# A change to a kernel

A Trainium2 kernel in raw Bass. Each change is traced through the code before it is run; then its result is given, and at the end why.

## The inputs

From the reference program:

~~~python
kernel_name = 'mk_adaln_d2_jaxref_r8_d1f6f8'
~~~

The reference program's inputs, by name, type and shape:

~~~text
L0_attn_x: float32 [16, 512, 128]
L0_attn_in_proj_w: float32 [128, 512]
L0_attn_conv_w: float32 [4, 1, 256]
L0_attn_conv_b: float32 [256]
L0_attn_x_proj_w: float32 [256, 48]
L0_attn_dt_proj_w: float32 [16, 256]
L0_attn_dt_proj_b: float32 [256]
L0_attn_A_log: float32 [256, 16]
L0_attn_D: float32 [256]
L0_attn_out_proj_w: float32 [256, 128]
L0_ffn_gate_w: float32 [8, 128]
L0_ffn_w1: float32 [8, 128, 512]
L0_ffn_b1: float32 [8, 512]
L0_ffn_w2: float32 [8, 512, 128]
L0_ffn_b2: float32 [8, 128]
L0_c: float32 [16, 128]
L0_wmod: float32 [128, 768]
L1_attn_Wq: float32 [128, 16, 64]
L1_attn_Wk: float32 [128, 16, 64]
L1_attn_Wv: float32 [128, 16, 64]
L1_attn_Wo: float32 [16, 64, 128]
L1_attn_proj: float32 [64, 64]
L1_attn_W1: float32 [128, 512]
L1_attn_b1: float32 [512]
L1_attn_W2: float32 [512, 128]
L1_attn_b2: float32 [128]
L1_attn_ln1_g: float32 [128]
L1_attn_ln1_b: float32 [128]
L1_attn_ln2_g: float32 [128]
L1_attn_ln2_b: float32 [128]
L1_ffn_gate_w: float32 [16, 128]
L1_ffn_w1: float32 [16, 64, 128]
L1_ffn_w2: float32 [16, 128, 64]
L1_ffn_sfc1: float32 [256, 128]
L1_ffn_sfc2: float32 [256, 128]
L1_ffn_sfc3: float32 [128, 256]
L1_c: float32 [16, 128]
L1_wmod: float32 [128, 768]
~~~

## The kernel

This version passes the check below. Parts that the changes do not touch are left out, as marked.

~~~python
from contextlib import ExitStack
import concourse.bass as bass
from concourse import mybir
F32 = mybir.dt.float32
F32R = mybir.dt.float32r
BF16 = mybir.dt.bfloat16
U32 = mybir.dt.uint32
ALU = mybir.AluOpType
ACT = mybir.ActivationFunctionType
AX = mybir.AxisListType
RMAX = bass.bass_isa.ReduceOp.max
P = 128
NB, T, D = 16, 512, 128
J = T // P
# ... lines 15 to 21 left out
FC = FF // P
# ... lines 23 to 28 left out
SC = 256 // P
# ... lines 30 to 36 left out
    at, where = 0, {}
# ... lines 38 to 42 left out
ONCE, ONCE_N = columns([("wmod0", 6 * D), ("wmod1", 6 * D), ("c0", NB), ("c1", NB),
                        ("wkT", HD), ("wqT", HD), ("proj", P)])
ONE, ONE_N = columns([("inw", 2 * DI), ("convw", G * TAPS), ("convb", G), ("xw", G * P), ("dtw", DI),
                      ("dtb", G), ("alog", G * NS), ("dskip", G), ("outw", G * D), ("gate", E0),
                      ("b1", E0 * FC), ("w2", E0 * FF), ("b2", J * D), ("wk", HD)])
TWO, TWO_N = columns([("wq", HD), ("mw1", E1 * HE), ("s1", SC * P), ("s2", SC * P), ("w1", FF),
# ... lines 49 to 54 left out
        self.sem, self.per = sem, per
# ... lines 56 to 59 left out
        self.eng, self.step_of, self.n, self.batch = eng, signal, 0, None
    def begin(self, batch):
        assert self.n in (0, self.step_of.per), (self.n, self.step_of.per)
        self.n, self.batch = 0, batch
    def step(self, ins):
        self.n += 1
        ins.then_inc(self.step_of.sem, 1)
        self.eng.wait_ge(*self.step_of(self.batch, self.n))
class Norm:
    def __init__(self, sb, sig, name, eps, xh=None):
# ... lines 70 to 75 left out
        self.sums, self.stats, self.veps, self.rstd, self.xhat, self.turned, self.out = (
            sig(name + "_" + n, 1) for n in ("sums", "stats", "veps", "rstd", "xhat", "turned", "out"))
def hold(eng, passed):
    eng.sem_inc(passed, 1)
def norm_dve(dve, ln, src, it, passed):
    norm_stats(dve, ln, src, it, passed)
    norm_apply(dve, ln, src, it)
# ... lines 83 to 92 left out
def norm_apply(dve, ln, src, it):
    dve.wait_ge(*ln.rstd(it, 1))
    for j in range(J):
        last = dve.tensor_scalar(ln.xh[:, j, :], src[:, j, :], ln.mv[:, j, 0:1], ln.rs[:, j:j + 1],
                                 ALU.subtract, ALU.mult)
    last.then_inc(ln.xhat.sem, 1)
# ... lines 99 to 104 left out
def norm_pe(pe, ln, ps, ident, it):
    pe.wait_ge(*ln.xhat(it, 1))
    for j in range(J):
        last = pe.transpose(ps[:, j * P:(j + 1) * P], ln.xh[:, j, :], ident)
    last.then_inc(ln.turned.sem, 1)
# ... lines 110 to 113 left out
def mid(ap, n):
    return ap.unsqueeze(1).to_broadcast([ap.shape[0], n, ap.shape[1]])
def inner(ap, m):
    return ap.unsqueeze(2).to_broadcast([ap.shape[0], ap.shape[1], m])
def adaln_depth2(nc, x, keep, once, one, up1, two, pick16, pickd, out):
    ctx = ExitStack()
    with ctx:
# ... lines 121 to 128 left out
        def sig(name, per):
            return Signal(sem(name), per)
        def sbuf(stack):
            def sb(name, shape, dt=F32):
                return stack.enter_context(nc.sbuf_tensor(name, shape, dt))
# ... lines 134 to 136 left out
        gate_rows = nc.dram_tensor("gate_rows", (4, NB, D), F32, kind="Internal").ap()
# ... lines 138 to 143 left out
        ident, iota, wv = (keep_sb[:, KEEP[n][0]:KEEP[n][0] + KEEP[n][1]] for n in ("ident", "iota", "wv"))
        modc = kept("modc", [P, 2, NB, 4])
# ... lines 146 to 150 left out
        banks = [ctx.enter_context(nc.psum_tensor(f"bank{n}", [P, T], F32))[:, :] for n in range(2)]
        pair = ctx.enter_context(nc.psum_tensor("banks23", [P, 2, T], F32))
        banks += [pair[:, n, :] for n in range(2)]
        banks += [ctx.enter_context(nc.psum_tensor(f"bank{n}", [P, T], F32))[:, :] for n in range(4, 8)]
# ... lines 155 to 262 left out
            S = sb("S", [P, T], BF16)
# ... lines 264 to 294 left out
            x2 = sb("x2", [P, J, D])
# ... lines 296 to 370 left out
            def batch_at(s, off):
                if not isinstance(s, int):
                    return s + off if off >= 0 else s - (-off)
                return s + off if 0 <= s + off < NB else None
            def roles(s):
                return tuple(batch_at(s, off) for off in (YES, BEF, NOW, NXT))
# ... lines 377 to 506 left out
                        act.activation(gT[:, :], bank1("gates")[:, 0:P], ACT.Copy).then_inc(gT_ok.sem, 1)
# ... lines 508 to 962 left out
                    def gates(b):
                        dve.wait_ge(*lexp(b, 1))
                        dve.wait_ge(*fsum(b, 0))
                        cB.step(dve.tensor_reduce(esum[:, :], ex[:, :, :], AX.X, ALU.add))
                        cB.step(dve.reciprocal(erec[:, :], esum[:, :]))
                        dve.wait_ge(*gturn(b, 0))
                        dve.tensor_tensor(gp[:, :, 0:E0], oh[:, :, :], inner(erec[:, :], E0),
                                          ALU.mult).then_inc(gw.sem, 1)
# ... lines 971 to 1084 left out
def sweep_two(nc, ctx, sem, sig, sbuf, banks, pair, ident, iota, wv, pq_dram, modc, ones, half, mxrun, nmx, two, pickd,
              gate_rows, x2_dram, h3_dram, kv_dram, out_v):
    with ExitStack() as part:
        sb = sbuf(part)
        two_sb = sb("two_sb", [P, TWO_N])
        def V2(name):
            at, n = TWO[name]
            return two_sb[:, at:at + n]
        b1c, b2r, g1, be1, g2, be2, gatew = (V2(n) for n in ("b1", "b2", "g1", "be1", "g2", "be2", "gate"))
# ... lines 1094 to 1106 left out
        h3 = sb("h3", [P, T])
        h3h = sb("h3h", [P, T], F32R)
        h3l = sb("h3l", [P, T], F32R)
# ... lines 1110 to 1123 left out
        at = sb("at", [P, 2, T])
        aT = sb("aT", [P, 2, T])
        o1T = sb("o1T", [P, T])
# ... lines 1127 to 1133 stand in the diff
        ee = sb("ee", [P, 2, T])
        hE = sb("hE", [P, FC, T])
        t6 = sb("t6", [P, J, D])
        x3 = sb("x3", [P, J, D])
        hT4 = sb("hT4", [P, T])
        h4h = sb("h4h", [P, T], F32R)
        h4l = sb("h4l", [P, T], F32R)
# ... lines 1141 to 1150 left out
        dT = sb("dT", [3 * 32, T], BF16)
        dR = sb("dR", [3 * 32, T])
        dRb = sb("dRb", [3 * 32, T], BF16)
        NX = MC + SC
        th = sb("th", [P, 2, T])
        sl = sb("sl", [P, 2, T])
        hm = sb("hm", [P, NX, T])
        fo = sb("fo", [P, J, D])
# ... lines 1159 to 1166 stand in the diff
         wo_ok, chainC) = (sig(n, p) for n, p in (
             ("sf", 1), ("hsb", 1), ("vsps", 2), ("evs_ok", 2), ("kvps", 2), ("kvb_ok", 1), ("qps", M), ("qd", M), ("qsq", M),
             ("qss", M), ("qu", M), ("qe", M), ("qt", M), ("qT_ok", M), ("num", M), ("rd_ok", M), ("at_ok", M),
             ("att", M), ("aT_ok", M), ("wo_ok", M), ("chainC", 2 * M)))
# ... lines 1171 to 1228 stand in the diff
                sp.dma_start(two_sb[:, :], two).then_inc(w_in, 16)
                sp.dma_start(pick[:, :, :], pickd).then_inc(w_in, 16)
                sp.dma_start(pq[:, :], pq_dram).then_inc(w_in, 16)
                def load_keys(c):
                    sp.wait_ge(*qd(c, 0))
                    sp.dma_start(h3[:, :], h3_dram[c]).then_inc(h3_in.sem, 16)
# ... lines 1235 to 1261 stand in the diff
                act.wait_ge(w_in, 48)
                for first in range(0, SPLIT_N, T):
# ... lines 1264 to 1270 stand in the diff
                    act.activation(h3h[:, :], h3[:, :], ACT.Copy).then_inc(h3_high.sem, 1)
                def square(m, c):
                    act.wait_ge(*qps(c, m + 1))
                    act.wait_ge(*qss(c, m - 1 if m >= 2 else 0))
                    act.activation(qsqb[:, m % 2, :], bankC(f"q{m}")[:, :], ACT.Square).then_inc(qsq.sem, 1)
# ... lines 1276 to 1278 left out
                def keys(c):
                    act.wait_ge(*kv_in(c, 16))
                    act.wait_ge(*kvb_ok(c, 0))
                    act.activation(sfac[:, :], kvl[:, HD + PR:], ACT.Exp, bias=nmx[:, 0:1]).then_inc(sf.sem, 1)
                    for s in range(2):
                        act.wait_ge(*vsps(c, s + 1))
                        act.activation(evs[:, s * T:(s + 1) * T], bankC(f"vs{s}")[:, :], ACT.Copy,
                                       scale=EPS_FEAT).then_inc(evs_ok.sem, 1)
# ... lines 1287 to 1295 left out
                def first_norm(d):
                    act.wait_ge(*L5.turned(d, 1))
                    act.wait_ge(*w2ps(d, 0))
                    act.activation(o1T[:, :], bankD("turn5")[:, :], ACT.Identity, scale=g1, bias=be1)\
                       .then_inc(L5.out.sem, 1)
                    act.wait_ge(*L5.out(d, 1))
                    act.activation(o1h[:, :], o1T[:, :], ACT.Copy).then_inc(o1_high.sem, 1)
# ... lines 1303 to 1327 stand in the diff
                    act.wait_ge(*xps(d, q + 1))
# ... lines 1329 to 1364 stand in the diff
                pool.memset(kvb[:, :, :], 0.0).then_inc(init, 1)
# ... lines 1366 to 1377 stand in the diff
                        norm_pool(pool, L6, half, d, passed)
                        pool.wait_ge(*L6.xhat(d, 1))
# ... lines 1380 to 1401 stand in the diff
                        w = halves("wq", s * T, T)
                    else:
# ... lines 1404 to 1422 stand in the diff
                                             wv[:, pr * P:(pr + 1) * P], start=True, stop=True)
                        last.then_inc(kvps.sem, 1)
                def residual(c):
                    pe.wait_ge(*L5.xhat(c, 0))
# ... lines 1427 to 1434 stand in the diff
                                            uq[:, m % 2, k * P:(k + 1) * P], ident)
                    last.then_inc(qt.sem, 1)
                def numerators(m, c):
                    s = m % 2
                    pe.wait_ge(*qT_ok(c, m + 1))
                    pe.wait_ge(*kvb_ok(c, 1))
                    pe.wait_ge(*at_ok(c, m))
                    for k in range(4):
                        at_k = (k % 2) * 2 * HW
# ... lines 1444 to 1451 stand in the diff
                                            at[:, m % 2, k * P:(k + 1) * P], ident)
                    last.then_inc(att.sem, 1)
                def output(m, c):
                    j, s = divmod(m, 2)
                    pe.wait_ge(*aT_ok(c, m + 1))
                    for k in range(4):
                        last = pe.matmul(banks[4][:, j * D:(j + 1) * D], aT[:, m % 2, k * P:(k + 1) * P],
# ... lines 1459 to 1473 stand in the diff
                            pe.matmul(banks[7][:, j * D:(j + 1) * D], o1T[:, j * P:(j + 1) * P], ident,
                                      start=False, stop=False, skip_group_check=True)
                    pe.wait_ge(*he(d, f + 1))
                    for j in range(J):
                        last = pe.matmul(banks[7][:, j * D:(j + 1) * D], hE[:, f, j * P:(j + 1) * P],
# ... lines 1479 to 1506 stand in the diff
                        pe.wait_ge(*d_mid(d, 1))
# ... lines 1508 to 1575 stand in the diff
                dve.wait_ge(w_in, 48)
                for n, first in enumerate(range(0, SPLIT_N, T)):
                    dve.wait_ge(w_high, n + 1)
                    dve.tensor_tensor(low[:, first:first + T], two_sb[:, first:first + T], high[:, first:first + T].bitcast(F32), ALU.subtract)\
# ... lines 1580 to 1585 left out
                cC, cD = Chain(dve, chainC), Chain(dve, chainD)
                attn = banks[4][:, :].rearrange("p (j d) -> p j d", j=J)
                ffn = banks[7][:, :].rearrange("p (j d) -> p j d", j=J)
                def low_half(low_part, x, high_half, high_ok, low_ok, it):
                    dve.wait_ge(*high_ok(it, 1))
                    dve.tensor_tensor(low_part[:, :], x[:, :], high_half[:, :].bitcast(F32), ALU.subtract)\
                       .then_inc(low_ok.sem, 1)
                def sum_keys(c):
                    dve.wait_ge(*h3_in(c, 16))
                    dve.wait_ge(*hsb(c, 0))
                    dve.tensor_reduce(hsum[:, :], h3[:, :], AX.X, ALU.add).then_inc(hsum_ok.sem, 1)
                    dve.wait_ge(*hsum_ok(c, 1))
                    dve.wait_ge(*vsps(c, 0))
                    dve.tensor_scalar(hsB[:, :], ones[:, :], hsum[:, 0:1], None, ALU.mult).then_inc(hsb.sem, 1)
# ... lines 1600 to 1611 left out
                def keys(c):
# ... lines 1613 to 1630 left out
                def quotient(m, c):
# ... lines 1632 to 1638 left out
                    dve.tensor_tensor(at[:, m % 2, :].rearrange("p (b h k) -> p b h k", b=2, h=4),
                                      heads[:, :, :, 0:DH], rds.unsqueeze(3).to_broadcast([P, 2, 4, DH]),
                                      ALU.mult).then_inc(at_ok.sem, 1)
# ... lines 1642 to 1650 stand in the diff
                def gates(d):
                    lg = bankD("lg")[:, 0:J * E1].rearrange("p (j e) -> p j e", j=J)
                    dve.wait_ge(*lg_ok(d, 1))
# ... lines 1654 to 1674 left out
                    dve.tensor_tensor(disp[:, :, :, 0:E1], oh1[:, :, :].unsqueeze(2).to_broadcast([P, J, 3, E1]),
                                      oh2[:, :, :].unsqueeze(2).to_broadcast([P, J, 3, E1]), ALU.add)\
                       .then_inc(disp_ok.sem, 1)
                def split_dispatch(d):
                    w = bankD("dT")
                    dve.wait_ge(*dT_ok(d, 1))
# ... lines 1681 to 1686 stand in the diff
                    dve.wait_ge(*th_ok(d, q + 1))
                    dve.wait_ge(*hm_ok(d, q - 1 if q >= 2 else 0))
                    dve.scalar_tensor_tensor(sl[:, q % 2, :], th[:, q % 2, :], 1.0, bankD(f"x{q}")[:, :],
                                             ALU.add, ALU.mult).then_inc(sl_ok.sem, 1)
                    dve.wait_ge(*sl_ok(d, q + 1))
                    dve.wait_ge(*yps(d, q + 1))
                    if q == 0:
# ... lines 1694 to 1752 stand in the diff
    import numpy as np
    import concourse.bacc as _bacc
    from concourse.bass_utils import run_bass_kernel_spmd as _run
    A = {k: np.asarray(v) for k, v in inputs.items()}
    def pack(where, width, parts):
        w = np.zeros((P, width), np.float32)
        for name, (first, n) in where.items():
# ... lines 1760 to 1764 left out
    def chunks(a, n):
# ... lines 1766 to 1771 left out
    ident = np.eye(P, dtype=np.float32)
# ... lines 1773 to 1799 left out
    two = pack(TWO, TWO_N, {
# ... lines 1801 to 1803 left out
        "be1": A["L1_attn_ln1_b"][:, None], "g2": np.tile(A["L1_attn_ln2_g"], (P, 1)),
        "be2": np.tile(A["L1_attn_ln2_b"], (P, 1)), "gate": A["L1_ffn_gate_w"].T,
# ... lines 1806 to 1820 left out
~~~

## The check

Each version is built for the chip and then run in the instruction-level simulator with its race detector on. The run must end, and the outputs must be finite and agree with the reference within bounds. A version can fail by a data race, a semaphore race, a deadlock, NaN or inf, wrong values, a read of memory that it has not written, or a refusal by the build. The simulator fills memory that was never written with NaN and refuses most reads of bytes that still belong to an earlier tile.

## Change 1, to the kernel above

~~~diff
--- before.py
+++ after.py
@@ -1127,7 +1127,9 @@
         o1h = sb("o1h", [P, T], F32R)
         o1l = sb("o1l", [P, T], F32R)
         x2 = sb("x2s", [P, J, D])
-        gab = sb("gab", [P, 2, D])
+        gab = sb("gab", [P, D])
+        gab2 = sb("gab2", [P, D])
+        nb1 = sb("nb1", [P, FC])
         gg = sb("gg", [P, D])
         gbe = sb("gbe", [P, D])
         vb = sb("vb", [P, 2, T])
@@ -1159,8 +1161,8 @@
         ob = sb("ob", [P, J, D])
         w_in, init, nmx_ok, passed, w_high, w_low = (
             sem(n) for n in ("w2_in", "init2", "nmx_ok", "passed2", "w_high", "w_low"))
-        h3_in, kv_in, x2_in, gab_in, res_out = (sig(n, 16) for n in ("h3_in", "kv_in", "x2_in", "gab_in", "res_out"))
-        gab_in.per = 32
+        h3_in, kv_in, x2_in, gab_in, gab2_in, res_out = (
+            sig(n, 16) for n in ("h3_in", "kv_in", "x2_in", "gab_in", "gab2_in", "res_out"))
         L5, L6, L7 = (Norm(sb, sig, n, e) for n, e in (("n5", EPS_ENC), ("n6", EPS_ENC), ("n7", EPS_MOD)))
         M = 2 * J
         (sf, hsb, vsps, evs_ok, kvps, kvb_ok, qps, qd, qsq, qss, qu, qe, qt, qT_ok, num, rd_ok, at_ok, att, aT_ok,
@@ -1171,58 +1173,72 @@
         hsum_ok, h3_high, h3_low, o1_high, o1_low, h4_high, h4_low, d_mid, d_rem, d_remb, d_low = (
             sig(n, 1) for n in ("hsum_ok", "h3_high", "h3_low", "o1_high", "o1_low", "h4_high", "h4_low", "d_mid", "d_rem",
                                 "d_remb", "d_low"))
-        (w1ps, vb_ok, ee_ok, em_ok, he, w2ps, gg_ok, t6a, t6b, x3_ok, lg_ok, gidx, gd_ok, gex_ok, disp_ok, dtp, dT_ok,
+        (w1ps, vb_ok, ee_ok, he, w2ps, gg_ok, t6a, t6b, x3_ok, x3_kept, lg_ok, gidx, gd_ok, gex_ok, disp_ok, dtp, dT_ok,
          xps, yps, th_ok, sl_ok, hm_ok, mo, fin, ob_ok, chainD) = (sig(n, p) for n, p in (
-             ("w1ps", FC), ("vb_ok", FC), ("ee_ok", FC), ("em_ok", FC), ("he", FC), ("w2ps", 1), ("gg_ok", 1), ("t6a", 1),
-             ("t6b", 1), ("x3_ok", 1), ("lg_ok", 1), ("gidx", 1), ("gd_ok", 1), ("gex_ok", 1), ("disp_ok", 1),
+             ("w1ps", FC), ("vb_ok", FC), ("ee_ok", FC), ("he", FC), ("w2ps", 1), ("gg_ok", 1), ("t6a", 1),
+             ("t6b", 1), ("x3_ok", 1), ("x3_kept", 1), ("lg_ok", 1), ("gidx", 1), ("gd_ok", 1), ("gex_ok", 1), ("disp_ok", 1),
              ("dtp", 1), ("dT_ok", 1), ("xps", NX), ("yps", NX), ("th_ok", NX), ("sl_ok", NX), ("hm_ok", NX),
              ("mo", 1), ("fin", 1), ("ob_ok", 1), ("chainD", 8)))
-        ringC = [("vs0", evs_ok, 1), ("vs1", evs_ok, 2), ("kv0", kvb_ok, 1), ("kv1", kvb_ok, 1)]
-        for t in range(M + 3):
-            if t < M:
-                ringC += [(f"q{t}", qsq, t + 1), (f"d{t}", qu, t + 1)]
-            if 1 <= t <= M:
-                ringC += [(f"t{t - 1}", qT_ok, t)]
-            if t >= 3:
-                ringC += [(f"a{t - 3}", aT_ok, t - 2)]
-        ringD = [("turn5", L5.out, 1)] + [(f"w{f}", vb_ok, f + 1) for f in range(FC)]
-        ringD += [("turn7", L7.out, 1), ("lg", gidx, 1)]
-        for q in range(NX):
-            if q == SC:
-                ringD += [("dT", d_rem, 1)]
-            ringD += [(f"x{q}", sl_ok, q + 1), (f"y{q}", hm_ok, q + 1)]
-        def make_ring(uses, first, size):
-            place = {name: n for n, (name, _, _) in enumerate(uses)}
+        SLOTS = M + 4
+        ATT, FEED, MOE, KEYS = 0, -1, -2, 1
+        XQ = {q + 1: q for q in range(NX)}
+        DOWN = {7: (0, 1), 8: (2, 3), 9: (4, 5), 10: (6, 7), 11: (8, 9)}
+        WF = {f + 1: f for f in range(FC)}
+        WD = {f + 2: f for f in range(FC)}
+        HALVES, NORM7 = 9, 10
+        def at_slot(slot, lag):
+            return slot - lag if 0 <= slot - lag < M else None
+        orderC, orderD = [], [("turn5", FEED, L5.out, 1), ("lg", MOE, gidx, 1)]
+        for slot in range(SLOTS):
+            if slot < M:
+                orderC += [(f"q{slot}", ATT, qsq, slot + 1), (f"d{slot}", ATT, qu, slot + 1)]
+            if at_slot(slot, 1) is not None:
+                orderC += [(f"t{slot - 1}", ATT, qT_ok, slot)]
+            if at_slot(slot, 3) is not None:
+                orderC += [(f"a{slot - 3}", ATT, aT_ok, slot - 2)]
+            if slot == HALVES:
+                orderC += [("vs0", KEYS, evs_ok, 1), ("vs1", KEYS, evs_ok, 2)]
+            if slot == HALVES + 1:
+                orderC += [("kv0", KEYS, kvb_ok, 1), ("kv1", KEYS, kvb_ok, 1)]
+            if slot == NORM7:
+                orderD += [("turn7", FEED, L7.out, 1)]
+            if slot in XQ:
+                q = XQ[slot]
+                orderD += [(f"x{q}", MOE, sl_ok, q + 1), (f"y{q}", MOE, hm_ok, q + 1)]
+            if slot in WF:
+                orderD += [(f"w{WF[slot]}", FEED, vb_ok, WF[slot] + 1)]
+            if slot == 1:
+                orderD += [("dT", MOE, d_rem, 1)]
+        def batch_at(s, off):
+            if not isinstance(s, int):
+                return s + off if off >= 0 else s - (-off)
+            return s + off if 0 <= s + off < NB else None
+        def make_ring(order, first, size):
+            place = {name: n for n, (name, _, _, _) in enumerate(order)}
             def bank(name):
                 return banks[first + place[name] % size]
-            def free(pe, name, b):
-                n = place[name]
-                if n >= size:
-                    _, done, count = uses[n - size]
-                    pe.wait_ge(*done(b, count))
-                else:
-                    back = max(k for k in range(len(uses)) if k % size == n % size)
-                    _, done, _ = uses[back]
-                    pe.wait_ge(*done(b, 0))
+            def free(pe, name, s):
+                at = place[name]
+                same = [u for n, u in enumerate(order) if n % size == at % size]
+                mine = [u for n, u in enumerate(order) if n % size == at % size and n < at]
+                for back, uses in ((0, mine), (1, same), (2, same)):
+                    for _, off, done, count in reversed(uses):
+                        batch = batch_at(s, off - back)
+                        if batch is not None:
+                            pe.wait_ge(*done(batch, count))
+                            return
             return bank, free
-        bankC, freeC = make_ring(ringC, 0, 2)
-        bankD, freeD = make_ring(ringD, 5, 2)
-        SLOTS = M + 4
-        def at_slot(slot, lag):
-            return slot - lag if 0 <= slot - lag < M else None
-        XQ = {7: (0, 1), 8: (2, 3), 9: (4, 5), 10: (6, 7), 11: (8, 9)}
-        DOWN = {8: (0, 1), 9: (2, 3), 10: (4, 5), 11: (6, 7)}
-        NORM7, GATES, DISPATCH, HALVES = 6, 7, 8, 9
-        WF = {1: (0, 1), 2: (2, 3)}
-        WD = {2: (0, 1), 3: (2, 3)}
+        bankC, freeC = make_ring(orderC, 0, 2)
+        bankD, freeD = make_ring(orderD, 5, 2)
+        def roles(s):
+            return tuple(batch_at(s, off) for off in (ATT, FEED, MOE, KEYS))
         def sweep(eng, step):
-            step(None, None, 0)
-            step(0, None, 1)
-            step(1, 0, 2)
-            with nc.Fori(2, NB - 1, engines=[eng.engine], hint_back_edge=True) as i:
-                step(i, i - 1, i + 1)
-            step(NB - 1, NB - 2, None)
-            step(None, NB - 1, None)
+            for s in range(-1, 3):
+                step(s)
+            with nc.Fori(3, NB - 1, engines=[eng.engine], hint_back_edge=True) as i:
+                step(i)
+            for s in range(NB - 1, NB + 2):
+                step(s)
         with nc.Block() as block:
             @block.sync
             def _(sp):
@@ -1235,27 +1251,33 @@
                     sp.wait_ge(*kvb_ok(c, 0))
                     sp.dma_start(kvl[:, :], kv_dram[c]).then_inc(kv_in.sem, 16)
                 def load_feed(d):
-                    sp.wait_ge(*x3_ok(d, 0))
+                    sp.wait_ge(*gg_ok(d, 0))
+                    sp.dma_start(gab[:, :], gate_rows[2, d].partition_broadcast(P)).then_inc(gab_in.sem, 16)
+                    sp.wait_ge(*x3_kept(d, 0))
+                    sp.wait_ge(*L7.xhat(d, 0))
                     sp.dma_start(x2[:, :, :].rearrange("p j d -> p (j d)"), x2_dram[d]).then_inc(x2_in.sem, 16)
-                    sp.wait_ge(*fin(d, 0))
-                    for k in range(2):
-                        sp.dma_start(gab[:, k, :], gate_rows[2 + k, d].partition_broadcast(P))\
-                          .then_inc(gab_in.sem, 16)
+                def load_gate(e):
+                    sp.wait_ge(*fin(e, 0))
+                    sp.dma_start(gab2[:, :], gate_rows[3, e].partition_broadcast(P)).then_inc(gab2_in.sem, 16)
                 def store(d):
                     sp.wait_ge(*ob_ok(d, 1))
                     sp.dma_start(out_v[d], ob[:, :, :]).then_inc(res_out.sem, 16)
-                load_keys(0)
-                load_keys(1)
-                load_feed(0)
-                load_keys(2)
-                store(0)
-                with sp.Fori(2, NB - 1) as i:
-                    load_feed(i - 1)
-                    load_keys(i + 1)
-                    store(i - 1)
-                for d in (NB - 2, NB - 1):
-                    load_feed(d)
-                    store(d)
+                def step(s):
+                    c, d, e, n = roles(s)
+                    if d is not None:
+                        load_feed(d)
+                    if e is not None:
+                        load_gate(e)
+                    if n is not None:
+                        load_keys(n)
+                    if e is not None:
+                        store(e)
+                for s in range(-1, 3):
+                    step(s)
+                with sp.Fori(3, NB - 1) as i:
+                    step(i)
+                for s in range(NB - 1, NB + 2):
+                    step(s)
                 sp.wait_ge(*res_out(NB, 0))
             @block.scalar
             def _(act):
@@ -1264,7 +1286,7 @@
                     act.activation(high[:, first:first + T], two_sb[:, first:first + T], ACT.Copy).then_inc(w_high, 1)
                 for first in range(0, HD, T):
                     act.activation(pq_high[:, first:first + T], pq[:, first:first + T], ACT.Copy).then_inc(w_high, 1)
-                act.wait_ge(nmx_ok, 1)
+                act.wait_ge(nmx_ok, 2)
                 def key_halves(c):
                     act.wait_ge(*h3_in(c, 16))
                     act.wait_ge(*qd(c, 0))
@@ -1303,25 +1325,30 @@
                 def elu(f, d):
                     act.wait_ge(*w1ps(d, f + 1))
                     act.wait_ge(*he(d, f - 1 if f >= 2 else 0))
-                    act.activation(vb[:, f % 2, :], bankD(f"w{f}")[:, :], ACT.Identity,
-                                   bias=b1c[:, f:f + 1]).then_inc(vb_ok.sem, 1)
-                    act.wait_ge(*em_ok(d, f + 1))
-                    act.activation(ee[:, f % 2, :], ee[:, f % 2, :], ACT.Exp).then_inc(ee_ok.sem, 1)
+                    act.activation(vb[:, f % 2, :], bankD(f"w{f}")[:, :], ACT.Identity, bias=b1c[:, f:f + 1])
+                    act.activation(ee[:, f % 2, :], bankD(f"w{f}")[:, :], ACT.Relu, scale=-1.0,
+                                   bias=nb1[:, f:f + 1]).then_inc(vb_ok.sem, 1)
+                    act.wait_ge(*vb_ok(d, f + 1))
+                    act.activation(ee[:, f % 2, :], ee[:, f % 2, :], ACT.Exp, scale=-1.0).then_inc(ee_ok.sem, 1)
                 def modulate(d):
                     act.wait_ge(*L7.turned(d, 1))
+                    act.wait_ge(*lg_ok(d, 0))
+                    act.activation(hT4[:, :], bankD("turn7")[:, :], ACT.Identity, scale=modc[:, 1, d, 3:4],
+                                   bias=modc[:, 1, d, 2:3]).then_inc(L7.out.sem, 1)
+                def feed_half(d):
+                    act.wait_ge(*L7.out(d, 1))
+                    act.wait_ge(*h4_low(d, 0))
                     act.wait_ge(*xps(d, 0))
                     act.wait_ge(*yps(d, 0))
-                    act.activation(hT4[:, :], bankD("turn7")[:, :], ACT.Identity, scale=modc[:, 1, d, 3:4],
-                                   bias=modc[:, 1, d, 2:3]).then_inc(L7.out.sem, 1)
-                    act.wait_ge(*L7.out(d, 1))
                     act.activation(h4h[:, :], hT4[:, :], ACT.Copy).then_inc(h4_high.sem, 1)
-                def gates(d):
-                    act.wait_ge(*gd_ok(d, 1))
+                def gates(e):
+                    act.wait_ge(*gd_ok(e, 1))
                     act.activation(gex[:, :], gd[:, :], ACT.Exp).then_inc(gex_ok.sem, 1)
-                def keep_dispatch(d):
-                    act.wait_ge(*dtp(d, 1))
-                    act.wait_ge(*yps(d, 0))
+                def keep_dispatch(e):
+                    act.wait_ge(*dtp(e, 1))
+                    act.wait_ge(*yps(e, 0))
                     act.activation(dT[:, :], bankD("dT")[0:96, :], ACT.Copy).then_inc(dT_ok.sem, 1)
+                def round_dispatch(d):
                     act.wait_ge(*d_rem(d, 1))
                     act.activation(dRb[64:96, :], dR[64:96, :], ACT.Copy).then_inc(d_remb.sem, 1)
                 def tanh(q, d):
@@ -1329,36 +1356,37 @@
                     act.wait_ge(*sl_ok(d, q - 1 if q >= 2 else 0))
                     act.activation(th[:, q % 2, :], bankD(f"x{q}")[:, :], ACT.Tanh, scale=0.5)\
                        .then_inc(th_ok.sem, 1)
-                def step(c, d, n):
+                def step(s):
+                    c, d, e, n = roles(s)
                     for slot in range(SLOTS):
-                        chunks = XQ.get(slot, ()) if d is not None else ()
+                        if e is not None and slot == 2:
+                            keep_dispatch(e)
+                        if n is not None and slot == HALVES:
+                            key_halves(n)
                         if c is not None and slot < M:
                             square(slot, c)
                         if d is not None and slot == 0:
                             first_norm(d)
-                        for q in chunks[:1]:
-                            tanh(q, d)
+                        if d is not None and slot == NORM7:
+                            modulate(d)
+                        if d is not None and slot == NORM7 + 1:
+                            feed_half(d)
+                        if e is not None and slot in XQ:
+                            tanh(XQ[slot], e)
                         if c is not None and slot < M:
                             feature(slot, c)
-                        if d is not None and slot == GATES:
-                            gates(d)
-                        if d is not None and slot == DISPATCH:
-                            keep_dispatch(d)
                         if c is not None and at_slot(slot, 1) is not None:
                             keep_features(at_slot(slot, 1), c)
-                        if d is not None:
-                            for f in WF.get(slot, ()):
-                                elu(f, d)
-                            if slot == NORM7:
-                                modulate(d)
-                        for q in chunks[1:]:
-                            tanh(q, d)
+                        if e is not None and slot == 0:
+                            gates(e)
+                        if e is not None and slot == 2:
+                            round_dispatch(e)
                         if c is not None and at_slot(slot, 3) is not None:
                             keep_quotient(at_slot(slot, 3), c)
+                        if d is not None and slot in WF:
+                            elu(WF[slot], d)
                         if n is not None and slot == HALVES:
-                            key_halves(n)
-                    if n is not None:
-                        keys(n)
+                            keys(n)
                 sweep(act, step)
             @block.gpsimd
             def _(pool):
@@ -1366,12 +1394,14 @@
                 pool.memset(disp[:, :, :, :], 0.0).then_inc(init, 1)
                 pool.tensor_scalar(nmx[:, :], mxrun[:, :], -1.0, None, ALU.mult).then_inc(nmx_ok, 1)
                 pool.wait_ge(w_in, 48)
-                def step(c, d, n):
+                pool.tensor_scalar(nb1[:, :], b1c, -1.0, None, ALU.mult).then_inc(nmx_ok, 1)
+                def step(s):
+                    c, d, e, n = roles(s)
                     if d is not None:
-                        pool.wait_ge(*gab_in(d, 32))
+                        pool.wait_ge(*gab_in(d, 16))
                         pool.wait_ge(*x3_ok(d, 0))
-                        pool.tensor_tensor(gg[:, :], g2, gab[:, 0, :], ALU.mult)
-                        pool.tensor_tensor(gbe[:, :], be2, gab[:, 0, :], ALU.mult).then_inc(gg_ok.sem, 1)
+                        pool.tensor_tensor(gg[:, :], g2, gab[:, :], ALU.mult)
+                        pool.tensor_tensor(gbe[:, :], be2, gab[:, :], ALU.mult).then_inc(gg_ok.sem, 1)
                         pool.wait_ge(*gg_ok(d, 1))
                         pool.wait_ge(*x2_in(d, 16))
                         pool.tensor_tensor(x2[:, :, :], x2[:, :, :], mid(gbe[:, :], J), ALU.add).then_inc(t6b.sem, 1)
@@ -1380,22 +1410,25 @@
                         pool.tensor_tensor(t6[:, :, :], L6.xh[:, :, :], mid(gg[:, :], J), ALU.mult).then_inc(t6a.sem, 1)
                         pool.wait_ge(*t6a(d, 1))
                         pool.wait_ge(*t6b(d, 1))
-                        pool.wait_ge(*ob_ok(d, 0))
-                        pool.wait_ge(*L7.xhat(d, 0))
-                        pool.tensor_tensor(x3[:, :, :], x2[:, :, :], t6[:, :, :], ALU.add).then_inc(x3_ok.sem, 1)
+                        pool.tensor_tensor(x2[:, :, :], x2[:, :, :], t6[:, :, :], ALU.add).then_inc(x3_ok.sem, 1)
                         norm_pool(pool, L7, half, d, passed)
                     if c is not None:
                         norm_pool(pool, L5, half, c, passed)
+                    if e is not None:
+                        pool.wait_ge(*fin(e, 1))
+                        pool.wait_ge(*res_out(e, 0))
+                        pool.tensor_tensor(ob[:, :, :], x3[:, :, :], fo[:, :, :], ALU.add).then_inc(ob_ok.sem, 1)
                     if d is not None:
-                        pool.wait_ge(*fin(d, 1))
-                        pool.wait_ge(*res_out(d, 0))
-                        pool.tensor_tensor(ob[:, :, :], x3[:, :, :], fo[:, :, :], ALU.add).then_inc(ob_ok.sem, 1)
+                        pool.wait_ge(*x3_ok(d, 1))
+                        pool.wait_ge(*ob_ok(d, 0))
+                        hold(pool, passed)
+                        pool.tensor_copy(x3[:, :, :], x2[:, :, :]).then_inc(x3_kept.sem, 1)
                 sweep(pool, step)
             @block.tensor
             def _(pe):
                 pe.wait_ge(w_in, 48)
                 pe.wait_ge(w_low, (SPLIT_N + HD) // T)
-                def query(m, c, name):
+                def query(m, c, name, s_at):
                     j, s = divmod(m, 2)
                     done = qps if name == "q" else qd
                     if name == "q":
@@ -1404,19 +1437,19 @@
                         w = pq_high[:, s * T:(s + 1) * T], pq_low[:, s * T:(s + 1) * T]
                     if m == 0:
                         pe.wait_ge(*h3_low(c, 1))
-                    freeC(pe, f"{name}{m}", c)
+                    freeC(pe, f"{name}{m}", s_at)
                     split_product(pe, bankC(f"{name}{m}"), (h3h[:, j * P:(j + 1) * P], h3l[:, j * P:(j + 1) * P]),
                                   w).then_inc(done.sem, 1)
-                def value_sums(c):
+                def value_sums(c, s_at):
                     pe.wait_ge(*hsb(c, 1))
                     for s in range(2):
-                        freeC(pe, f"vs{s}", c)
+                        freeC(pe, f"vs{s}", s_at)
                         pe.matmul(bankC(f"vs{s}")[:, :], hsB[:, :], wv[:, s * T:(s + 1) * T],
                                   start=True, stop=True).then_inc(vsps.sem, 1)
-                def key_values(c):
+                def key_values(c, s_at):
                     pe.wait_ge(*kv_in(c, 16))
                     for s in range(2):
-                        freeC(pe, f"kv{s}", c)
+                        freeC(pe, f"kv{s}", s_at)
                         for r in range(PR // 2):
                             pr = s * (PR // 2) + r
                             last = pe.matmul(bankC(f"kv{s}")[:, r * P:(r + 1) * P], kvl[:, pr * P:(pr + 1) * P],
@@ -1427,8 +1460,8 @@
                     for j in range(J):
                         pe.matmul(banks[4][:, j * D:(j + 1) * D], h3[:, j * P:(j + 1) * P], ident,
                                   start=(j == 0), stop=False, skip_group_check=True)
-                def turn_features(m, c):
-                    freeC(pe, f"t{m}", c)
+                def turn_features(m, c, s_at):
+                    freeC(pe, f"t{m}", s_at)
                     pe.wait_ge(*qe(c, m + 1))
                     for k in range(4):
                         last = pe.transpose(bankC(f"t{m}")[:, k * P:(k + 1) * P],
@@ -1444,8 +1477,8 @@
                         last = pe.matmul(pair[:, k // 2, at_k:at_k + 2 * HW], qT[:, m % 2, k * P:(k + 1) * P],
                                          kvb[:, 4 * s + k, :], start=True, stop=True)
                     last.then_inc(num.sem, 1)
-                def turn_quotient(m, c):
-                    freeC(pe, f"a{m}", c)
+                def turn_quotient(m, c, s_at):
+                    freeC(pe, f"a{m}", s_at)
                     pe.wait_ge(*at_ok(c, m + 1))
                     for k in range(4):
                         last = pe.transpose(bankC(f"a{m}")[:, k * P:(k + 1) * P],
@@ -1459,15 +1492,16 @@
                                          wo[:, 4 * s + k, :], start=False, stop=(s == 1 and k == 3),
                                          skip_group_check=True)
                     last.then_inc(wo_ok.sem, 1)
-                def feed_first(f, d):
+                def feed_first(f, d, s_at):
                     if f == 0:
                         pe.wait_ge(*o1_low(d, 1))
-                    freeD(pe, f"w{f}", d)
+                    freeD(pe, f"w{f}", s_at)
                     split_product(pe, bankD(f"w{f}"), halves("w1", f * P, P), (o1h[:, :], o1l[:, :]))\
                         .then_inc(w1ps.sem, 1)
-                def feed_second(f, d):
+                def feed_second(f, d, moe):
                     if f == 0:
-                        pe.wait_ge(*fin(d, 0))
+                        if moe is not None:
+                            pe.wait_ge(*fin(moe, 0))
                         pe.matmul(banks[7][:, :], ones[0:1, :], b2r[0:1, :], start=True, stop=False,
                                   skip_group_check=True)
                         for j in range(J):
@@ -1479,28 +1513,28 @@
                                          w2[:, f, :], start=False, stop=(f == FC - 1), skip_group_check=True)
                     if f == FC - 1:
                         last.then_inc(w2ps.sem, 1)
-                def logits(d):
-                    freeD(pe, "lg", d)
+                def logits(d, s_at):
+                    freeD(pe, "lg", s_at)
                     pe.wait_ge(*L7.out(d, 1))
                     for j in range(J):
                         last = pe.matmul(bankD("lg")[:, j * E1:(j + 1) * E1], hT4[:, j * P:(j + 1) * P], gatew,
                                          start=True, stop=True)
                     last.then_inc(lg_ok.sem, 1)
-                def turn_dispatch(d):
-                    freeD(pe, "dT", d)
+                def turn_dispatch(d, s_at):
+                    freeD(pe, "dT", s_at)
                     pe.wait_ge(*disp_ok(d, 1))
                     for j in range(J):
                         last = pe.transpose(bankD("dT")[0:96, j * P:(j + 1) * P],
                                             disp[:, j, :, :].rearrange("p k e -> p (k e)"), ident)
                     last.then_inc(dtp.sem, 1)
-                def hidden(q, d):
+                def hidden(q, d, s_at):
                     w = halves("s1", q * P, P) if q < SC else halves("mw1", (q - SC) * P, P)
                     if q == 0:
                         pe.wait_ge(*h4_low(d, 1))
-                    freeD(pe, f"x{q}", d)
+                    freeD(pe, f"x{q}", s_at)
                     split_product(pe, bankD(f"x{q}"), w, (h4h[:, :], h4l[:, :])).then_inc(xps.sem, 1)
-                def factor(q, d):
-                    freeD(pe, f"y{q}", d)
+                def factor(q, d, s_at):
+                    freeD(pe, f"y{q}", s_at)
                     if q < SC:
                         last = split_product(pe, bankD(f"y{q}"), halves("s2", q * P, P), (h4h[:, :], h4l[:, :]))
                     else:
@@ -1508,68 +1542,63 @@
                         pe.wait_ge(*d_low(d, 1))
                         last = pe.matmul(bankD(f"y{q}"), pick[:, q - SC, :], dT[:, :], start=True, stop=True)
                     last.then_inc(yps.sem, 1)
-                def down(q, d):
+                def down(q, d, feed):
                     w = s3w[:, q, :] if q < SC else mw2[:, q - SC, :]
                     if q == 0:
-                        pe.wait_ge(*L6.xhat(d, 1))
+                        if feed is not None:
+                            pe.wait_ge(*L6.xhat(feed, 1))
+                        pe.wait_ge(*fin(d, 0))
                     pe.wait_ge(*hm_ok(d, q + 1))
                     for j in range(J):
                         last = pe.matmul(banks[7][:, j * D:(j + 1) * D], hm[:, q, j * P:(j + 1) * P], w,
                                          start=(q == 0 and j == 0), stop=(q == NX - 1), skip_group_check=True)
                     if q == NX - 1:
                         last.then_inc(mo.sem, 1)
-                def step(c, d, n):
+                def step(s):
+                    c, d, e, n = roles(s)
                     for slot in range(SLOTS):
-                        chunks = XQ.get(slot, ()) if d is not None else ()
                         if c is not None and slot < M:
-                            query(slot, c, "q")
-                        if d is not None and slot == 0:
-                            freeD(pe, "turn5", d)
-                            norm_pe(pe, L5, bankD("turn5"), ident, d)
-                        for q in chunks[:1]:
-                            hidden(q, d)
-                        if c is not None and slot >= M:
+                            query(slot, c, "q", s)
+                        if slot == 0:
+                            if d is not None:
+                                freeD(pe, "turn5", s)
+                                norm_pe(pe, L5, bankD("turn5"), ident, d)
+                            if e is not None:
+                                logits(e, s)
+                        if c is not None and at_slot(slot, 4) is not None:
                             output(at_slot(slot, 4), c)
                         if c is not None and slot < M:
-                            query(slot, c, "d")
+                            query(slot, c, "d", s)
                         if c is not None and slot == 3:
                             residual(c)
-                        if c is not None and 4 <= slot < M:
-                            output(at_slot(slot, 4), c)
-                        if d is not None:
-                            for f in WF.get(slot, ()):
-                                feed_first(f, d)
-                            for q in DOWN.get(slot, ()):
-                                down(q, d)
+                        if d is not None and slot == NORM7:
+                            freeD(pe, "turn7", s)
+                            norm_pe(pe, L7, bankD("turn7"), ident, d)
+                        if e is not None and slot in XQ:
+                            hidden(XQ[slot], e, s)
                         if c is not None and at_slot(slot, 1) is not None:
-                            turn_features(at_slot(slot, 1), c)
-                        if d is not None and slot == NORM7:
-                            freeD(pe, "turn7", d)
-                            norm_pe(pe, L7, bankD("turn7"), ident, d)
-                        for q in chunks[:1]:
-                            factor(q, d)
-                        for q in chunks[1:]:
-                            hidden(q, d)
+                            turn_features(at_slot(slot, 1), c, s)
+                        if e is not None and slot in XQ:
+                            factor(XQ[slot], e, s)
                         if c is not None and at_slot(slot, 2) is not None:
                             numerators(at_slot(slot, 2), c)
-                        for q in chunks[1:]:
-                            factor(q, d)
+                        if c is not None and at_slot(slot, 3) is not None:
+                            turn_quotient(at_slot(slot, 3), c, s)
                         if d is not None:
-                            for f in WD.get(slot, ()):
-                                feed_second(f, d)
-                        if c is not None and at_slot(slot, 3) is not None:
-                            turn_quotient(at_slot(slot, 3), c)
-                        if d is not None:
-                            if slot == NORM7:
-                                logits(d)
-                            if slot == DISPATCH - 1:
-                                turn_dispatch(d)
-                    if n is not None:
-                        value_sums(n)
-                        key_values(n)
-                    if d is not None:
-                        down(NX - 2, d)
-                        down(NX - 1, d)
+                            if slot in WF:
+                                feed_first(WF[slot], d, s)
+                            if slot in WD:
+                                feed_second(WD[slot], d, e)
+                        if e is not None:
+                            if slot == 1:
+                                turn_dispatch(e, s)
+                            for q in DOWN.get(slot, ()):
+                                down(q, e, d)
+                        if n is not None:
+                            if slot == HALVES:
+                                value_sums(n, s)
+                            if slot == HALVES + 1:
+                                key_values(n, s)
                 sweep(pe, step)
             @block.vector
             def _(dve):
@@ -1642,9 +1671,6 @@
                 def elu(f, d):
                     if f == 0:
                         dve.wait_ge(*w2ps(d, 0))
-                    dve.wait_ge(*vb_ok(d, f + 1))
-                    dve.wait_ge(*he(d, f - 1 if f >= 2 else 0))
-                    dve.tensor_scalar(ee[:, f % 2, :], vb[:, f % 2, :], 0.0, None, ALU.min).then_inc(em_ok.sem, 1)
                     dve.wait_ge(*ee_ok(d, f + 1))
                     dve.scalar_tensor_tensor(hE[:, f, :], ee[:, f % 2, :], -1.0, vb[:, f % 2, :],
                                              ALU.add, ALU.max).then_inc(he.sem, 1)
@@ -1681,6 +1707,7 @@
                     dve.tensor_tensor(dT[32:64, :], w[32:64, :], dT[32:64, :], ALU.subtract).then_inc(d_mid.sem, 1)
                     dve.wait_ge(*d_low(d, 0))
                     dve.tensor_tensor(dR[64:96, :], w[64:96, :], dT[64:96, :], ALU.subtract).then_inc(d_rem.sem, 1)
+                def low_dispatch(d):
                     dve.wait_ge(*d_remb(d, 1))
                     dve.tensor_tensor(dT[64:96, :], dR[64:96, :], dRb[64:96, :], ALU.subtract).then_inc(d_low.sem, 1)
                 def silu(q, d):
@@ -1694,59 +1721,62 @@
                         dve.wait_ge(*mo(d, 0))
                     dve.scalar_tensor_tensor(hm[:, q, :], sl[:, q % 2, :], 0.5, bankD(f"y{q}")[:, :],
                                              ALU.mult, ALU.mult).then_inc(hm_ok.sem, 1)
-                def step(c, d, n):
+                def step(s):
+                    c, d, e, n = roles(s)
                     cC.begin(c)
-                    cD.begin(d)
+                    cD.begin(e)
                     for slot in range(SLOTS):
-                        chunks = XQ.get(slot, ()) if d is not None else ()
+                        if e is not None and slot == 2:
+                            split_dispatch(e)
+                        if e is not None and slot == 3:
+                            low_dispatch(e)
+                        if n is not None and slot == HALVES:
+                            dve.wait_ge(*qd(n, 0))
+                            low_half(h3l, h3, h3h, h3_high, h3_low, n)
+                            sum_keys(n)
                         if c is not None and slot < M:
                             exponent(slot, c)
                         if d is not None and slot == 0:
                             dve.wait_ge(*w1ps(d, 0))
                             low_half(o1l, o1T, o1h, o1_high, o1_low, d)
-                        if c is not None and slot == SLOTS - 1:
-                            dve.wait_ge(*wo_ok(c, M))
-                            dve.wait_ge(*L5.turned(c, 0))
-                            norm_stats(dve, L5, attn, c, passed)
-                        if d is not None and slot == GATES:
-                            gates(d)
-                        if d is not None and slot == DISPATCH:
-                            split_dispatch(d)
-                        for q in chunks[:1]:
-                            silu(q, d)
-                        if c is not None and slot == SLOTS - 1:
-                            norm_apply(dve, L5, attn, c)
+                        if e is not None and slot == 0:
+                            gates(e)
                         if d is not None:
-                            for f in WF.get(slot, ()):
-                                elu(f, d)
-                            if slot == 4:
+                            if slot == 6:
                                 dve.wait_ge(*w2ps(d, 1))
                                 dve.wait_ge(*t6a(d, 0))
                                 norm_stats(dve, L6, ffn, d, passed)
+                            if slot == 7:
+                                norm_apply(dve, L6, ffn, d)
+                            if slot == NORM7 + 1:
+                                dve.wait_ge(*yps(d, 0))
+                                low_half(h4l, hT4, h4h, h4_high, h4_low, d)
+                            if slot in WD:
+                                elu(WD[slot], d)
+                        if e is not None and slot in XQ:
+                            silu(XQ[slot], e)
                         if c is not None and at_slot(slot, 2) is not None:
                             quotient(at_slot(slot, 2), c)
-                        for q in chunks[1:]:
-                            silu(q, d)
                         if d is not None:
-                            if slot == 4:
-                                norm_apply(dve, L6, ffn, d)
-                            if slot == 5:
+                            if slot == 8:
                                 dve.wait_ge(*x3_ok(d, 1))
                                 dve.wait_ge(*L7.turned(d, 0))
-                                norm_dve(dve, L7, x3, d, passed)
-                            if slot == NORM7:
-                                dve.wait_ge(*yps(d, 0))
-                                low_half(h4l, hT4, h4h, h4_high, h4_low, d)
-                        if n is not None and slot == HALVES:
-                            dve.wait_ge(*qd(n, 0))
-                            low_half(h3l, h3, h3h, h3_high, h3_low, n)
-                            sum_keys(n)
+                                norm_stats(dve, L7, x2, d, passed)
+                            if slot == 9:
+                                norm_apply(dve, L7, x2, d)
+                    if c is not None:
+                        dve.wait_ge(*wo_ok(c, M))
+                        dve.wait_ge(*L5.turned(c, 0))
+                        norm_stats(dve, L5, attn, c, passed)
                     if n is not None:
                         keys(n)
-                    if d is not None:
-                        dve.wait_ge(*mo(d, 1))
-                        dve.wait_ge(*ob_ok(d, 0))
-                        dve.tensor_tensor(fo[:, :, :], ffn, mid(gab[:, 1, :], J), ALU.mult).then_inc(fin.sem, 1)
+                    if c is not None:
+                        norm_apply(dve, L5, attn, c)
+                    if e is not None:
+                        dve.wait_ge(*mo(e, 1))
+                        dve.wait_ge(*ob_ok(e, 0))
+                        dve.wait_ge(*gab2_in(e, 16))
+                        dve.tensor_tensor(fo[:, :, :], ffn, mid(gab2[:, :], J), ALU.mult).then_inc(fin.sem, 1)
                 sweep(dve, step)
 def kernel(**inputs):
     import ml_dtypes
~~~

### Trace

1. The diff, hunk by hunk.
 - Buffers: `gab` shrinks to `[P, D]`; `gab2` `[P, D]` and `nb1` `[P, FC]` are added.
 - Semaphores: `gab2_in` and `x3_kept` are added, `em_ok` goes, and `gab_in` falls to 16 per batch.
 - Rings: `orderC`/`orderD` carry a role offset; roles are ATT 0, FEED -1, MOE -2, KEYS +1; steps run -1 to NB+1.
 - SP: one gate row per load, `load_gate` is new, and `x2` reloads behind `x3_kept` and `L7.xhat`.
 - ACT: `elu` becomes Relu then Exp; `modulate` splits; dispatch moves one step later.
 - Pool: `nb1`, an in-place sum into `x2`, a late `ob`, and a copy of `x2` into `x3`.
 - PE and DVE: new slot order; bank 7 is shared by FEED and MOE.

2. Trips. s=-1 gives n=0; s=0 gives c=0, n=1; s=1 gives c=1, d=0; s=2 gives c=2, d=1, e=0. `Fori(3, NB - 1)` covers 3 to 14. Then s=15 gives c=15, d=14, e=13; s=16 gives d=15, e=14; s=17 gives e=15 alone. Every role covers batches 0 to 15 once.

3. Does the ring order match PE? M=8, SLOTS=12, and `DOWN` names 0 to 9, so NX=10; FC=4 from the old `WF`. orderD indices: turn5 0, lg 1, x0 2, y0 3, w0 4, dT 5, x1 6, y1 7, w1 8, x2 9, y2 10, w2 11, x3 12, y3 13, w3 14, then x/y pairs to y8 24, turn7 25, x9 26, y9 27. PE issues turn5, lg in slot 0, then turn7, x, y, w, dT inside each slot: the same order. There are 28 uses, so parity repeats. orderC has 8+8+8+8+4=36, also even, and PE runs a6, vs0, vs1 in slot 9 and a7, kv0, kv1 in slot 10, as listed.

4. Edge trips of `free`. At s=1, w0 skips x0 (MOE is None) and takes turn5's `L5.out(0,1)`. At s=2, lg skips y9 (batch -1) and takes turn7's `L7.out(0,1)`. At s=17, x0 skips turn5 and takes x9 of batch 14. Each wait names the last real user of the bank.

5. Can the new slots lock? y1 (odd) waits `d_rem(e,1)`: DVE makes it at the start of slot 2 from `dT_ok`, which ACT makes at the start of slot 2 from `dtp`, which PE issued in slot 1. y2 waits `d_low`: DVE slot 3, from `d_remb` in ACT slot 2, behind `keep_features(1)`, which needs t1 in PE slot 2. x1's free needs `vb_ok(d,1)` from ACT slot 1. No cycle. y9 waits `L7.out(d,1)`: ACT slot 10, after PE's turn7 in slot 10, after DVE's `norm_apply` in slot 9. vs1 (index 32) waits a6's `aT_ok`, which ACT gives in slot 9 before `keys`. No cycle there either.

6. Keys: `load_keys(n)` waits `qd(n,0)`, met by PE in slot 7 of the same step; DVE and ACT ask for `h3` in slot 9. SP's earlier waits in the step (`gg_ok`, `x3_kept`, `L7.xhat`, `fin`) are all counts of the previous step. Met.

7. `elu`. With v = x+b1, Relu(-x-b1) is -min(v,0), and Exp with scale -1 gives exp(min(v,0)). `nb1` is written by Pool after `w_in` 48; ACT waits `nmx_ok` 2, and the `nmx` write is counted too. `vb_ok` sits on the second reader of the bank, then ACT waits it before Exp. The removed DVE waits are covered: `ee_ok` follows `vb_ok`, and ACT's `he` wait protects both slots of `vb` and `ee`.

8. Bank 7. FEED writes it in slots 2 to 5; L6 reads it in slots 6 and 7; `down(0)` in slot 7 waits `L6.xhat(feed,1)`. `feed_second` waits `fin(moe,0)`, the previous step's `fin`. At s=2 that value is 0: is batch 0's L6 read then uncovered? PE's turn7 at s=1 waited `L7.xhat(0,1)`, which DVE reaches through `x3_ok`, which Pool reaches through `L6.xhat(0,1)`. Covered.

9. `hT4`. `modulate(d)` waits `lg_ok(d,0)` but not `h4_low`. Was DVE's earlier `low_half` read finished? PE's `hidden(0)` waits `h4_low(e,1)` and precedes turn7 on PE, whose `L7.turned` ACT waits. Matmuls start and complete in program order, as the Trainium skill says for TensorE. Closed. `feed_half` rewrites `h4h` behind `xps(d,0)` and `yps(d,0)`, which include x9 and y9 of slot 10.

10. `x2`, `gab`, `gab2`. `x2` is read by Pool's copy and by L7; SP waits `x3_kept(d,0)` and `L7.xhat(d,0)` before the reload. `gab` reloads behind `gg_ok`, `gab2` behind `fin`; both reads are behind their 16.

11. `x3`: who orders the write with the read? The write, at the end of Pool's step: `pool.tensor_copy(x3[:, :, :], x2[:, :, :]).then_inc(x3_kept.sem, 1)`. The read, in the next step: `pool.tensor_tensor(ob[:, :, :], x3[:, :, :], fo[:, :, :], ALU.add)`, after `fin(e, 1)` and `res_out(e, 0)`. Pool itself never waits `x3_kept`; only SP does, in `load_feed`. In a step with d present the chain holds: at s=2, SP's load of batch 1 waits `x3_kept` at 1, and Pool waits `x2_in(1,16)` before reaching `ob`. The same holds to s=16.

12. At s=17, d is None. SP skips `load_feed`, and Pool skips the whole first block with `x2_in`. Pool comes straight from the copy of batch 15 (s=16) to `fin(15,1)` and `res_out(15,0)`. `res_out` at 15×16 follows stores of batches up to 14, from `ob_ok` up to 15, raised before the copy. `fin(15,1)` comes from DVE, which waited `mo(15,1)`, `ob_ok(15,0)` and `gab2_in(15,16)`; `gab2_in` comes from SP behind `fin(15,0)`. PE's and ACT's work on batch 15 takes `h4h` and `hT4` from L7, which reads `x2`, not `x3`. `x3_kept` reaching 16 is waited by nobody.

13. Does queue order close it? Both are Pool instructions on the same partitions. The Trainium skill's GPSIMD page says completion releases whoever waits on the instruction's semaphore and does not hold back the next Pool instruction; a core starts its next share after finishing its own. Its proven stale case crosses cores, and this one does not, so the page does not make the read stale. But it grants completion only through the semaphore, and this kernel guards its own Pool reads that way: `gg_ok(d, 1)`, `t6a(d, 1)`, `t6b(d, 1)`, and the new `x3_ok(d, 1)` before the copy. `hold` stands before the copy, not after it, and only increments `passed`.

14. Remaining places. The ordering of `fo`, `ob`, `hm` and `hE` closes on `ob_ok`, `res_out`, `mo` and `w2ps`. Space grows by only FC words. The name lists and period lists match in order.

15. Weighing: rings, banks and slots close. The one access without an ordering edge is Pool's last read of `x3` at s=17, after the copy at s=16. In time the copy is long finished by then, so values would be right. A detector that needs a semaphore edge reports a data race; one that accepts Pool's own order lets the kernel pass. Forecast: a data race on `x3` in the final step, with a pass as the near alternative.

Verdict before the run: it fails with a data race (chance of passing: 46 in 100).

### Result

The version failed with a data race.

~~~text
RaceCondition: Single-core race (core 0)
READ(x3) without proper synchronization with prior op WRITE(x3) which is Pool instruction #607, but this READ is only synchronized with Pool instructions through #606.
Prior Instruction I-8848 :  PL TensorCopy out=[dt.float32@x3_set:[[512, 128], [1, 512]]] in=[dt.float32@x2s_set:[[512, 128], [1, 512]]]  update:S[x3_kept]++1
Current Instruction I-8851 :  PL TensorTensor wait:S[res_out]>=240 out=[dt.float32@ob_set:[[512, 128], [1, 512]]] in=[dt.float32@x3_set:[[512, 128], [1, 512]], dt.float32@fo_set:[[512, 128], [1, 512]]] op=AluOpType.add  update:S[ob_ok]++1
~~~

## Trying a fix

Steps 11 to 13 found it: the missing `x3_kept` edge leaves Pool's add (I-8851) ordered only through #606, while the copy (I-8848) is #607. `S[res_out]>=240` is 15×16, so this is batch 15 at s=17. The add itself must wait for that copy.

~~~diff
--- before.py
+++ after.py
@@ -1416,4 +1416,5 @@
                         norm_pool(pool, L5, half, c, passed)
                     if e is not None:
+                        pool.wait_ge(*x3_kept(e, 1))
                         pool.wait_ge(*fin(e, 1))
                         pool.wait_ge(*res_out(e, 0))
~~~

The copy for batch e ends the previous Pool step and brings `x3_kept` to e+1, exactly what the new wait asks, also at s=2 and s=17. The next increment follows this wait on Pool, so it adds neither a cycle nor a semaphore race. No space is added. The message concerns the last step, so most accesses were already checked; what remains is a later race there or wrong values. Chance of passing: 88 in 100.

The patched version passed the check.

The run confirms that waiting for the copy of the same batch removes the race and that no second fault stood behind it; the patched version was not run on a chip. The patch cures the fault. At s=2 to 16 its order already follows from `x2_in(d, 16)`, so it adds order at s=17 alone, gives up no part of the change and needs no second place mended.

## Why change 1 failed

The deciding rule comes from the message: Pool's program order does not count as synchronisation, and a semaphore path or an explicit drain of Pool must stand between write and read. Before change 1, DVE waited `x3_ok(d, 1)` and L7 read `x3` itself, so `fin` implied a complete write.

Chip harm is unclear: the stale reads that the Trainium skill's GPSIMD page reports as measured cross cores, while here each core reads its own share.

The trace in hindsight. Steps 11 and 12 decided it, and they hold: they followed `x3_kept` to its only waiter, SP, and to the step where SP skips `load_feed`. Recounted: 28 and 36 ring entries, `vs1` at index 32, `x3_kept` waited only up to 15 before the patch; all hold. Step 15's "In time the copy is long finished by then, so values would be right" is a guess about timing that no run shows. The first result settles step 15's doubt about the checker; neither run settles the chip.

To carry over. When a buffer is written in one step of a software pipeline and read in a later one, on the same Pool queue too, this check wants a semaphore path from write to read in every step, or, where both are compute instructions on the same queue, an explicit drain between them. Trace it separately in the fill and drain steps, where roles whose waits supplied that path may be None.
